# A change to a kernel

A Trainium2 kernel in raw Bass. Each change is traced through the code before it is run; then its result is given, and at the end why.

## The inputs

From the reference program:

~~~python
kernel_name = 'mk_gnn_ffn_d2_gnn_r8_4e0767'
~~~

The reference program's inputs, by name, type and shape:

~~~text
x: float32 [1250, 512]
src: int32 [20000]
dst: int32 [20000]
edge_attr_4: float32 [20000, 4]
edge_attr_8: float32 [20000, 8]
edge_weight: float32 [20000]
L0_gnn_weight: float32 [512, 512]
L0_gnn_bias: float32 [512]
L0_ffn_ln1_g: float32 [512]
L0_ffn_ln1_b: float32 [512]
L0_ffn_wq: float32 [512, 512]
L0_ffn_wk: float32 [512, 512]
L0_ffn_wv: float32 [512, 512]
L0_ffn_wo: float32 [512, 512]
L0_ffn_ln2_g: float32 [512]
L0_ffn_ln2_b: float32 [512]
L0_ffn_wr: float32 [512, 64]
L0_ffn_w1: float32 [64, 512, 256]
L0_ffn_b1: float32 [64, 256]
L0_ffn_w2: float32 [64, 256, 512]
L0_ffn_b2: float32 [64, 512]
L1_gnn_W_up0: float32 [128, 128]
L1_gnn_W_up1: float32 [128, 128]
L1_gnn_W_mlp1: float32 [8, 64]
L1_gnn_W_mlp2: float32 [64, 64]
L1_gnn_W_mlp3: float32 [64, 64]
L1_gnn_W_mlp4: float32 [64, 512]
L1_gnn_W_out0: float32 [256, 128]
L1_gnn_W_out1: float32 [256, 128]
L1_ffn_router_w1: float32 [128, 512]
L1_ffn_router_b1: float32 [128]
L1_ffn_router_w2: float32 [8, 128]
L1_ffn_router_b2: float32 [8]
L1_ffn_norm_s_w: float32 [512]
L1_ffn_norm_s_b: float32 [512]
L1_ffn_norm_t_w: float32 [512]
L1_ffn_norm_t_b: float32 [512]
L1_ffn_sp_in_w: float32 [4, 1536, 512]
L1_ffn_sp_in_b: float32 [4, 1536]
L1_ffn_sp_out_w: float32 [4, 512, 512]
L1_ffn_sp_out_b: float32 [4, 512]
L1_ffn_tq_w: float32 [4, 512, 512]
L1_ffn_tq_b: float32 [4, 512]
L1_ffn_tk_w: float32 [4, 512, 512]
L1_ffn_tk_b: float32 [4, 512]
L1_ffn_tv_w: float32 [4, 512, 512]
L1_ffn_tv_b: float32 [4, 512]
L1_ffn_tp_w: float32 [4, 512, 512]
L1_ffn_tp_b: float32 [4, 512]
L1_ffn_cross_in_w: float32 [1536, 512]
L1_ffn_cross_in_b: float32 [1536]
L1_ffn_cross_out_w: float32 [512, 512]
L1_ffn_cross_out_b: float32 [512]
L1_ffn_norm_mlp_w: float32 [512]
L1_ffn_norm_mlp_b: float32 [512]
L1_ffn_mlp_w1: float32 [2048, 512]
L1_ffn_mlp_b1: float32 [2048]
L1_ffn_mlp_w2: float32 [512, 2048]
L1_ffn_mlp_b2: float32 [512]
~~~

## The kernel

This version passes the check below. Parts that the changes do not touch are left out, as marked.

~~~python
from contextlib import ExitStack, contextmanager
import numpy as np
import concourse.bass as bass
from concourse import mybir
F32 = mybir.dt.float32
BF16 = mybir.dt.bfloat16
I32 = mybir.dt.int32
U32 = mybir.dt.uint32
ALU = mybir.AluOpType
ACT = mybir.ActivationFunctionType
AX = mybir.AxisListType.X
N = 1250
D = 512
TN = 125
NT = N // TN
DC = D // 128
E = 20000
EC = E // TN
TE = 128
NS = (E + NT * (TE - 1)) // TE
# ... lines 21 to 26 left out
ROW = 16
HEADS = 8
HD = D // HEADS
EXPERTS = 64
# ... lines 31 to 37 left out
PCOL = {}
# ... lines 39 to 97 left out
def normalize(nc, c, x, x_out=None, last_out=None, keep=None, targets=(), router=None, counted=False, next_in=None):
    with ExitStack() as ctx:
        sb = lambda name, shape, dt=F32: ctx.enter_context(nc.sbuf_tensor(f"{name}_{nc.next_id()}", shape, dt))
# ... lines 101 to 114 left out
        if router:
# ... lines 116 to 120 left out
            shifts, weight, spread = sb("ro_shifts", [TN, 1]), sb("ro_weight", [TN, NT]), sb("ro_spread", [TN, 128])
# ... lines 122 to 265 left out
def mlp(nc, c, src_t, w1_d, w2_d, b1, b2_d, res, part_d, out_d):
# ... lines 267 to 273 left out
    with ExitStack() as ctx:
        sb = lambda name, shape, dt=F32: ctx.enter_context(nc.sbuf_tensor(f"{name}_{nc.next_id()}", shape, dt))
# ... lines 276 to 282 left out
        part = sb("ml_part", [TN, NT, D])
        b2 = sb("ml_b2", [TN, D])
        ph = ctx.enter_context(nc.psum_tensor(f"ml_ph_{nc.next_id()}", [128, 2, 512], F32))
        py = ctx.enter_context(nc.psum_tensor(f"ml_py_{nc.next_id()}", [128, 6, 512], F32))
        with stage(nc, "w_in0", "w_in1", "parts_in", "with_part", "with_bias", "s_high", "s_low", "w_high", "w_low",
# ... lines 288 to 290 left out
            w_in = (w_in0, w_in1)
# ... lines 292 to 417 left out
def attention(nc, c, q_src, kv_src, out_t, wq_d, wk_d, wv_d, bq_d, bk_d, scratch, causal=False, pick=None, send=None,
# ... lines 419 to 424 left out
    with ExitStack() as ctx:
        new = lambda at: (lambda name, shape, dt=F32: at.enter_context(nc.sbuf_tensor(f"{name}_{nc.next_id()}", shape, dt)))
        sb = new(ctx)
# ... lines 428 to 432 left out
        sb = new(main)
# ... lines 434 to 447 left out
        bank = main.enter_context(nc.psum_tensor(f"at_pb_{nc.next_id()}", [128, 8, 512], F32))
# ... lines 449 to 475 left out
        for ci, (kind, half) in enumerate(parts):
# ... lines 477 to 511 left out
        with stage(nc, "bias_in", "bias_set", "s_high", "s_low", "w_in0", "w_in1", "w_high", "w_low", "summed", "high",
# ... lines 513 to 518 left out
            w_in, kq_in = (w_in0, w_in1), (kq_in0, kq_in1)
# ... lines 520 to 580 left out
            def _(pool):
# ... lines 582 to 593 left out
                def scale(x):
                    j, k = norms[x]
                    lo, hi = CHUNKS[k]
                    pool.wait_ge(inv_in, 32 * (x + 1))
                    pool.wait_ge(added, NT * j + min(4 * k + 4, NT))
                    dst = out_t[:, j, lo:hi].rearrange("q (i p) -> q i p", p=TN)
                    by = inverse_all[:, 0:hi - lo].rearrange("q (p i) -> q i p", p=TN)
                    pool.tensor_tensor(dst, dst, by, ALU.mult).then_inc(scaled, 1)
# ... lines 602 to 881 left out
def attention_by_key(nc, c, q_src, kv_src, out_t, wq_d, wk_d, wv_d, bq_d, bk_d, scratch, pick=None, send=None,
# ... lines 883 to 888 left out
    with ExitStack() as ctx:
        new = lambda at: (lambda name, shape, dt=F32: at.enter_context(nc.sbuf_tensor(f"{name}_{nc.next_id()}", shape, dt)))
        sb = new(ctx)
# ... lines 892 to 894 left out
        sb = new(main)
        RINGS, DEEP = 4, 8
# ... lines 897 to 901 left out
        PASSES = 2 * HEADS
        part = sb("ak_part", [TN, PASSES, 5, 3])
# ... lines 904 to 915 left out
        bank = main.enter_context(nc.psum_tensor(f"ak_pb_{nc.next_id()}", [128, 8, 512], F32))
# ... lines 917 to 941 left out
        for ci, (kind, half) in enumerate(parts):
# ... lines 943 to 950 left out
        before = [max((y for y in range(x) if bank_of[y] == bank_of[x]), default=-1) for x in range(NI)]
# ... lines 952 to 956 left out
        gain = lambda ci: HD ** -0.5 if parts[ci][0] == "q" else 1.0
# ... lines 958 to 964 stand in the diff
        fresh_from = lambda half, x: QUARTERS[0][1] * 2 - QUARTERS[1][0] if half == 1 and x == 0 else 0
        pieces_at = {u: [] for u in range(-LEAD, DUOS + 2)}
        for P in range(PASSES):
            for k in range(15):
                pieces_at[NT // 2 * P - LEAD + k // 3].append((P, k // 3, k % 3))
        sums_at = {NT // 2 * (P + 1) + 1: P for P in range(PASSES)}
        slot_of, sum_slot, user = {}, {}, []
        for u in range(-LEAD, DUOS + 2):
            for x in pieces_at[u]:
                slot_of[x] = len(user)
                user.append(x)
            if u in sums_at:
# ... lines 977 to 983 stand in the diff
        in_pool = {t: n for n, g in enumerate(by_pool) for t in g}
        in_dve = {t: n for n, g in enumerate(by_dve) for t in g}
        with stage(nc, "bias_in", "bias_set", "s_high", "s_low", "w_in0", "w_in1", "w_high", "w_low", "summed", "high",
                   "low", "saved", "first_in", "kq_in0", "kq_in1", "ones_set", "filled", "freed", "max_ready", "row_in",
                   "scored", "exp_done", "pv_done", "pool_added", "dve_added", "sums_out", "o_out", "total_in", "inv_made", "inv_out",
                   "inv_in", "scaled", "last_inv", "last_scaled", "sent", "early_in",
                   "columns_in", *(f"stored{r}" for r in range(RINGS))) as (
                block, bias_in, bias_set, s_high, s_low, w_in0, w_in1, w_high, w_low, summed, high, low, saved,
                first_in, kq_in0, kq_in1, ones_set, filled, freed, max_ready, row_in, scored, exp_done, pv_done,
                pool_added, dve_added, sums_out, o_out, total_in, inv_made, inv_out, inv_in, scaled, last_inv, last_scaled,
                sent, early_in, columns_in, *stored):
            w_in, kq_in = (w_in0, w_in1), (kq_in0, kq_in1)
            again = (2, 4, 6)
            @block.sync
            def _(sp):
                e = sp.value_load(pick, min_val=0, max_val=3) if pick is not None else None
                def load(ci):
                    kind, half = parts[ci]
                    sp.dma_start(w_raw[:, ci % 2, :, :], w_d[kind](e, half)).then_inc(w_in[ci % 2], 16)
                if not ahead:
                    load(0)
                if biased and not ahead:
                    for n, b in enumerate((bq_d, bk_d)):
                        sp.dma_start(bias[:, n, :], b(e)).then_inc(bias_in, 16)
# ... lines 1008 to 1035 left out
                for P in range(PASSES):
# ... lines 1037 to 1042 left out
                    if P % 4 == 0:
# ... lines 1044 to 1049 left out
                        else:
                            sp.wait_ge(scored, 4 * NT * j)
                            sp.wait_ge(early_in, 16)
                            sp.dma_start(w_out.bitcast(F32), wo_d).then_inc(early_in, 16)
                sp.wait_ge(early_in, 32)
                sp.wait_ge(row_in, 80 * PASSES)
# ... lines 1056 to 1058 left out
            def _(pool):
                if send is not None:
                    table_d, sent_rows, slots = send
                def send_to(a, b):
                    for t in range(a, b):
                        pool.indirect_dma_start(table_d, bass.IndirectOffsetOnAxis(ap=slots[:, t:t + 1], axis=0),
                                                sent_rows[:, t, :], None).then_inc(sent, 16)
# ... lines 1066 to 1068 left out
                first = 56 if send is not None else 0
                if send is not None:
# ... lines 1071 to 1074 left out
                    pool.memset(kb[1][h][MAXROW, :].bitcast(F32), 1.0).then_inc(ones_set, 1)
                pool.wait_ge(ones_set, 4)
# ... lines 1077 to 1083 stand in the diff
                    pool.tensor_tensor(dst, dst, inv_rows[64 * h:64 * h + 64, P % 2, cut:2 * w], ALU.mult).then_inc(scaled, 1)
                    pool.wait_ge(scaled, P + 1)
# ... lines 1086 to 1093 stand in the diff
                        w = wide(P % 2)
                        to = acc[:, P % 2, 0, :, 0:w]
                        at = lambda t: p[:, (NT * P + t) % DEEP, :, 0:w]
                        if x:
                            pool.wait_ge(pool_added, x)
                        if n == 0:
                            if P >= 2:
                                pool.wait_ge(filled, sum_slot[P - 2] + 1)
                            pool.tensor_tensor(to, at(tiles[0]), at(tiles[1]), ALU.add).then_inc(pool_added, 1)
                        else:
                            pool.tensor_tensor(to, to, at(tiles[0]), ALU.add).then_inc(pool_added, 1)
# ... lines 1105 to 1112 stand in the diff
            def _(pe):
                def slot_free(k):
# ... lines 1115 to 1122 stand in the diff
                    P, i, n = pieces_at[u][m]
                    j, h, half = P // 4, P // 2 % 2, P % 2
                    k = slot_of[P, i, n]
                    if P % 4 == 0 and i == 0 and n == 0 and j >= 1:
                        pe.wait_ge(kq_in[j % 2], 16 * LOADS * ((j + 1) // 2))
# ... lines 1128 to 1166 left out
                def scores(s):
# ... lines 1168 to 1180 left out
                    keys = slice(TN * t, TN * t + TN)
                    at = lambda x: bank[0:TN, 2 * ((s + 1) % 2) + x, 0:wide(half)]
                    for x in range(2):
                        pe.matmul(at(x), ka[j % 2][h][:, keys], qa[j % 2][h][:, slice(*chunk(half, x))], start=True, stop=False)
                    for x in range(2):
                        ins = pe.matmul(at(x), kb[j % 2][h][0:65, keys], qb[j % 2][h][0:65, slice(*chunk(half, x))],
                                        start=False, stop=True)
                    ins.then_inc(scored, 1)
                def values(s):
                    j, h, half, t = place(s)
# ... lines 1191 to 1197 stand in the diff
                    ins.then_inc(pv_done, 1)
                def sums(P):
                    k, w = sum_slot[P], wide(P % 2)
                    slot_free(k)
                    pe.wait_ge(dve_added, len(by_dve) * (P + 1))
                    pe.wait_ge(pool_added, len(by_pool) * (P + 1))
# ... lines 1204 to 1220 left out
            def _(act):
                def split(ci):
                    if loads_by(ci):
                        act.wait_ge(w_in[ci % 2], loads_by(ci))
                    if ci >= 2:
                        act.wait_ge(summed, begin[ci - 1])
                    act.activation(w_hi[:, ci % 2, :, :], raw(ci), ACT.Copy, scale=gain(ci)).then_inc(w_high, 1)
                def split_src(src, n):
                    act.activation(s_hi[:, :, slice(*CHUNKS[n])], src[:, :, slice(*CHUNKS[n])], ACT.Copy).then_inc(s_high, 1)
# ... lines 1230 to 1234 left out
                for x, (ci, kind, j, n) in enumerate(items):
# ... lines 1236 to 1241 left out
                    if kind == "v":
                        act.activation(v[:, 2 * n:2 * n + 2, 4 * j:4 * j + 4, :],
                                       bank[0:TN, bank_of[x], :].rearrange("p (i h d) -> p i h d", i=2, h=4), ACT.Copy)\
# ... lines 1245 to 1248 left out
                        act.wait_ge(stored[r], stores_by(x, r))
                    act.activation(ring[:, r, 0, 0:m], bank[:, bank_of[x], 0:m], ACT.Identity,
# ... lines 1251 to 1263 stand in the diff
                    act.wait_ge(pv_done, NT * (P + 1))
                    for x in range(2):
                        (a, b), cut = chunk(half, x), fresh_from(half, x)
                        act.activation(out_t[64 * h:64 * h + 64, j, a + cut:b],
                                       bank[64 * x:64 * x + 64, 6 + P % 2, cut:wide(half)], ACT.Copy).then_inc(o_out, 1)
                def take_sums(P):
                    w = wide(P % 2)
                    act.wait_ge(filled, sum_slot[P] + 1)
                    if P >= 2:
                        act.wait_ge(total_in, 32 * (P - 1))
                    act.activation(sums_row[:, P % 2, 0:w], bank[:, 4 + sum_slot[P] % 2, 0:w], ACT.Copy).then_inc(sums_out, 1)
                    act.wait_ge(sums_out, P + 1)
                    for x in range(2):
                        act.dma_start(total[0:w // 4, P, x, :],
                                      sums_row[64 * x:64 * x + 1, P % 2, 0:w].rearrange("o (p i) -> o p i", i=4)).then_inc(total_in, 16)
                def send_inverse(P):
                    w = wide(P % 2)
                    act.wait_ge(inv_made, P + 1)
                    act.dma_start(r_flat[2 * MOSTQ * P:2 * MOSTQ * P + 2 * w].rearrange("(x p i) -> p x i", x=2, i=4),
                                  inv[0:w // 4, P, :, :]).then_inc(inv_out, 16)
                def spread_inverse(P):
                    h, w = P // 2 % 2, wide(P % 2)
                    act.wait_ge(inv_out, 16 * (P + 1))
                    if P >= 2:
                        act.wait_ge(scaled, P - 1)
                    act.dma_start(inv_rows[64 * h:64 * h + 64, P % 2, 0:2 * w],
                                  r_flat[2 * MOSTQ * P:2 * MOSTQ * P + 2 * w].rearrange("(o n) -> o n", o=1).to_broadcast((64, 2 * w)))\
                        .then_inc(inv_in, 16)
                for r in range(RINGS):
                    act.wait_ge(stored[r], stores_by(NI, r))
                for s in range(STEPS):
                    act.wait_ge(scored, s + 1)
                    if s >= DEEP:
                        P, t = divmod(s - DEEP, NT)
                        act.wait_ge(pv_done, s - DEEP + 1)
                        if t in in_pool:
                            act.wait_ge(pool_added, len(by_pool) * P + in_pool[t] + 1)
                        else:
# ... lines 1302 to 1309 stand in the diff
                def split(ci):
                    dve.wait_ge(w_high, ci + 1)
                    dve.scalar_tensor_tensor(w_lo[:, ci % 2, :, :], raw(ci), gain(ci),
                                             w_hi[:, ci % 2, :, :].bitcast(F32), ALU.mult, ALU.subtract).then_inc(w_low, 1)
                def split_src(src, n, done):
                    dve.wait_ge(s_high, done + n + 1)
                    dve.tensor_tensor(s_lo[:, :, slice(*CHUNKS[n])], src[:, :, slice(*CHUNKS[n])], s_hi[:, :, slice(*CHUNKS[n])].bitcast(F32),
                                      ALU.subtract).then_inc(s_low, 1)
                def max_piece(u, m):
# ... lines 1319 to 1323 left out
                    dve.tensor_reduce(part[:, P, i, n:n + 1], bank[0:TN, 4 + k % 2, 0:MAX_CUTS[n][1] - MAX_CUTS[n][0]],
                                      AX, ALU.max, negate=True).then_inc(freed, 1)
                    if (i, n) == (4, 2):
                        dve.wait_ge(freed, pieces_by(k))
                        dve.tensor_reduce(neg[:, P, :], part[:, P, :, :], AX, ALU.min).then_inc(max_ready, 1)
                split_src(q_src, 0, 0)
                split(0)
                if biased:
                    if not ahead:
                        dve.wait_ge(bias_in, 32)
# ... lines 1334 to 1357 left out
                def add(s):
# ... lines 1359 to 1365 left out
                    at = lambda u: p[:, (NT * P + u) % DEEP, :, 0:w]
                    dve.wait_ge(exp_done, s + 1)
                    if n == 0:
                        if P >= 2:
                            dve.wait_ge(filled, sum_slot[P - 2] + 1)
                        dve.tensor_tensor(to, at(by_dve[0][0]), at(t), ALU.add).then_inc(dve_added, 1)
                    else:
                        dve.wait_ge(dve_added, x)
                        dve.tensor_tensor(to, to, at(t), ALU.add).then_inc(dve_added, 1)
                def invert(P):
                    w = wide(P % 2)
                    dve.wait_ge(total_in, 32 * (P + 1))
                    dve.reciprocal(inv[0:w // 4, P, :, :], total[0:w // 4, P, :, :]).then_inc(inv_made, 1)
                def scale(P):
                    j, h, half = P // 4, P // 2 % 2, P % 2
                    w, cut = wide(half), fresh_from(half, 0)
                    dve.wait_ge(inv_in, 16 * (P + 1))
# ... lines 1383 to 1395 stand in the diff
                        dve.tensor_tensor(out_t[64 * h:64 * h + 64, j, a + cut:b],
                                          bank[64 * x:64 * x + 64, 6 + P % 2, cut:w], inverse[64 * x:64 * x + 64, cut:w],
                                          ALU.mult).then_inc(last_scaled, 1)
                for u in range(DUOS + 2):
# ... lines 1400 to 1403 left out
                    max_piece(u, 2)
# ... lines 1405 to 1419 stand in the diff
    w_high, w_low, o_high, o_low = sems
    def high(act):
        for k in range(DC):
            act.activation(w_hi[:, k, :], w[:, k, :], ACT.Copy).then_inc(w_high, 1)
# ... lines 1424 to 1427 left out
    def high_o(act, n):
        a, b = CHUNKS[n]
        for k in range(DC):
            act.activation(o_hi[:, k, a:b], o_t[:, k, a:b], ACT.Identity if bv is not None else ACT.Copy,
# ... lines 1432 to 1451 left out
        sb = lambda name, shape, dt=F32: ctx.enter_context(nc.sbuf_tensor(f"{name}_{nc.next_id()}", shape, dt))
# ... lines 1453 to 1516 left out
def out_features(nc, c, o_t, w, next_in, residual_d=None):
    F32R = mybir.dt.float32r
    with ExitStack() as ctx:
        sb = lambda name, shape, dt=F32: ctx.enter_context(nc.sbuf_tensor(f"{name}_{nc.next_id()}", shape, dt))
# ... lines 1521 to 1573 left out
def load_first(c, w_d, bias_d=(), pick=None):
    def issue(sp, sem):
        e = sp.value_load(pick, min_val=0, max_val=3) if pick is not None else None
        sp.dma_start(c.w_first[:, :, :], w_d(e, 0)).then_inc(sem, 16)
        for n, b in enumerate(bias_d):
            sp.dma_start(c.columns[:, n, :], b(e)).then_inc(sem, 16)
        sp.wait_ge(sem, 16 * (1 + len(bias_d)))
    return issue
# ... lines 1582 to 1590 left out
class Slots:
# ... lines 1592 to 1600 left out
        self.count, self.ntile, self.delta = (new(n, [128, NT]) for n in ("count", "ntile", "delta"))
# ... lines 1602 to 1607 left out
        for to, of in in_two(self.key[:, :], key_d.rearrange("(p t) -> p t", p=TN)):
# ... lines 1609 to 1634 left out
    def starts(self, dve, own):
        run, start, count, count_i, ntile, off = self.run, self.start, self.count, self.count_i, self.ntile, self.off
# ... lines 1637 to 1647 left out
    def ranks(self, dve, own, ps, at, n):
        _, j, m = self.banks[n]
        dve.wait_ge(self.counted, len(self.banks) + n + 1)
        own.mark(dve.tensor_tensor(self.val[:, j:j + m, :].rearrange("p a b -> p (a b)"),
                                   self.run[0:TN, j * EC:(j + m) * EC], ps[0:TN, at + n, 0:m * EC], ALU.add))
# ... lines 1653 to 1657 left out
    def split(self, dve, own):
        own.join()
        own.step(dve.tensor_reduce(self.slot[:, :], self.val[:, :, :].rearrange("p j t -> p t j"), AX, ALU.add))
        own.step(dve.tensor_copy(self.slot_i[:, :], self.slot[:, :]))
# ... lines 1662 to 1669 stand in the diff
    with ExitStack() as ctx:
        sb = lambda name, shape, dt=F32: ctx.enter_context(nc.sbuf_tensor(f"{name}_{nc.next_id()}", shape, dt))
        other, weight = sb("so_other", [TN, EC], I32), sb("so_w", [TN, EC])
        a4, a8 = sb("so_a4", [TN, EC * 4]), sb("so_a8", [TN, EC * 8])
        zero = sb("so_zero", [128, NS1 * ROW])
        base = sb("so_base", [128, NS])
# ... lines 1676 to 1681 stand in the diff
        stats, mv = sb("ln_stats", [TN, NT, 6]), sb("ln_mv", [TN, NT, 2])
        root, shift = sb("ln_root", [TN, NT]), sb("ln_shift", [TN, NT])
        n_t, w, p = sb("pt_nt", [128, 2, DC, TN]), sb("pt_w", [128, DC, D]), sb("pt_y", [TN, 2, D])
        bias = sb("g0_bias", [TN, D])
        got, hot = sb("g0_got", [128, RING, D]), sb("g0_hot", [128, HOT, TN])
        ps = ctx.enter_context(nc.psum_tensor(f"so_ps_{nc.next_id()}", [128, 8, 512], F32))
# ... lines 1688 to 1703 stand in the diff
                for to, of in in_two(other[:, :], edges_in("dst")):
                    sp.dma_start(to, of).then_inc(loaded, 16)
                for to, of in in_two(weight[:, :], edges_in("edge_weight")):
                    sp.dma_start(to, of).then_inc(loaded, 16)
                sp.dma_start(w[:, :, :], a["L0_gnn_weight"].rearrange("(k p) o -> p k o", p=128)).then_inc(w_in, 16)
                sp.dma_start(bias[:, :], a["L0_gnn_bias"].to_broadcast((TN, D))).then_inc(bias_in, 16)
                two.load(sp, a["dst"], key1_in)
                for to, of in in_two(a4[:, :], row3(a["edge_attr_4"])):
                    sp.dma_start(to, of).then_inc(loaded, 16)
                for to, of in in_two(a8[:, :], row3(a["edge_attr_8"])):
                    sp.dma_start(to, of).then_inc(loaded, 16)
# ... lines 1715 to 1722 left out
            def _(pool):
                rows_i = rows1[:, :, :].bitcast(I32)
                pool.memset(zero[:, :], 0.0).then_inc(zeroed, 1)
                pool.wait_ge(loaded, 128)
                pool.wait_ge(key0_in, 32)
                pool.tensor_copy(rows_i[:, :, 0], one.key[:, :]).then_inc(packed1, 1)
                pool.tensor_copy(rows1[:, :, 2], weight[:, :]).then_inc(packed1, 1)
                pool.memset(rows1[:, :, 3], 0.0).then_inc(packed1, 1)
                pool.tensor_copy(rows1[:, :, 4:8], a4[:, :].rearrange("p (t c) -> p t c", c=4)).then_inc(packed1, 1)
                pool.tensor_copy(rows1[:, :, 8:16], a8[:, :].rearrange("p (t c) -> p t c", c=8)).then_inc(packed1, 1)
                pool.wait_ge(bias_in, 16)
# ... lines 1734 to 1747 left out
            def _(pe):
                def turn(i):
                    pe.wait_ge(normed, i + 1)
# ... lines 1751 to 1754 left out
                    ins.then_inc(turned, 1)
# ... lines 1756 to 1766 left out
                pe.wait_ge(w_in, 16)
                turn(0)
                for i in range(FIRST):
                    project(i)
# ... lines 1771 to 1777 stand in the diff
                    if i == 24:
                        two.count_all(pe, c, ps)
# ... lines 1780 to 1786 left out
                    pe.matmul(ps[0:TN, 4 + i % 4, :], hot[:, i % HOT, :], got[:, i % RING, :], start=True, stop=True)\
                        .then_inc(summed, 1)
            @block.scalar
            def _(act):
                for n, h in enumerate((slice(0, NT // 2), slice(NT // 2, NT))):
                    for to, of in in_two(acc[:, h, :], tiles_of(a["x"])[:, h, :]):
                        act.dma_start(to, of).then_inc(x_in[n], 16)
                act.wait_ge(var, 1)
                act.activation(root[:, :], root[:, :], ACT.Sqrt).then_inc(rooted, 1)
                act.wait_ge(shifted, 1)
                def normal(i):
                    act.activation(y[:, i, :], acc[:, i, :], ACT.Identity, bias=shift[:, i:i + 1], scale=root[:, i:i + 1])\
                        .then_inc(normed, 1)
                def keep(i):
                    act.wait_ge(turned, i + 1)
                    if i >= 2:
                        act.wait_ge(p_sum, i - 1)
                    act.activation(n_t[:, i % 2, :, :], ps[:, i % 2, 0:DC * TN].rearrange("p (k n) -> p k n", k=DC), ACT.Copy)\
                        .then_inc(t_copied, 1)
# ... lines 1806 to 1812 stand in the diff
                        keep(i + 1)
                    act.wait_ge(p_sum, i + 1)
# ... lines 1815 to 1820 stand in the diff
                dve.wait_ge(key0_in, 32)
                one.buckets(dve, own, local[:, :])
# ... lines 1823 to 1836 left out
                dve.tensor_scalar(root[:, :], mv[:, :, 1], EPS, None, ALU.add).then_inc(var, 1)
                one.split(dve, own)
                dve.wait_ge(rooted, 1)
                own.step(dve.reciprocal(root[:, :], root[:, :]))
                dve.scalar_tensor_tensor(shift[:, :], mv[:, :, 0], -1.0, root[:, :], ALU.mult, ALU.mult).then_inc(shifted, 1)
                dve.wait_ge(loaded, 128)
                own.mark(dve.tensor_copy(part[:, :], one.part_i[:, :]))
# ... lines 1844 to 1857 stand in the diff
                own.step(dve.tensor_copy(both_i[:, :], ps[:, 4, 0:NS]))
                own.mark(dve.tensor_scalar(near_i[:, :], both_i[:, :], PACK - 1, None, ALU.bitwise_and))
# ... lines 1860 to 1862 left out
                def second(i):
                    if i == 16:
                        dve.wait_ge(key1_in, 32)
                        dve.wait_ge(packed1, 5)
                        two.buckets(dve, own, rows1[:, :, 1])
# ... lines 1868 to 1880 left out
                    if i == 60:
                        two.split(dve, own)
                        dve.scalar_tensor_tensor(slots1[:, :], two.part_i[:, :], float(NS1), two.tile_i[:, :],
                                                 ALU.mult, ALU.add).then_inc(placed, 1)
                    if i == 64:
                        tile_owners(dve, own, c, base, off1, base1, PAIRS)
                for i in range(NS + 4):
# ... lines 1888 to 1893 left out
                    if t >= 0:
                        at = dve.value_load(base0[0:1, t:t + 1], min_val=0, max_val=NT - 1)
# ... lines 1896 to 1906 left out
def route_tokens(nc, c, xn_t, wr_d, b2_d, slot_tok, y_row, gate, part_d, acc, prefetch):
    with ExitStack() as ctx:
        sb = lambda name, shape, dt=F32: ctx.enter_context(nc.sbuf_tensor(f"{name}_{nc.next_id()}", shape, dt))
# ... lines 1910 to 1919 left out
        before = sb("rt_before", [TN, NT, EXPERTS])
# ... lines 1921 to 1925 left out
        spread = sb("rt_spread", [TN, NT, EXPERTS])
        spread_t = sb("rt_spreadt", [EXPERTS, NT, TN])
        part = sb("rt_part", [TN, NT, D])
        ps = ctx.enter_context(nc.psum_tensor(f"rt_ps_{nc.next_id()}", [128, 8, 512], F32))
        turn_bank = (0, 1, 5)
        with stage(nc, "loaded", "own", "logits", "shifted", "exps", "hot_ready", "ranked", "named_ready", "tokens",
# ... lines 1932 to 1988 left out
            def _(dve):
# ... lines 1990 to 2015 left out
                count = lambda n: c.iota[0:TN, 0:n].unsqueeze(1).to_broadcast((TN, NT, n))
# ... lines 2017 to 2060 left out
def run_experts(nc, c, z_d, slot_tok, w1, w2, w1_d, w2_d, y_d):
    XS = 8
    MC = FF // 128
    with ExitStack() as ctx:
        sb = lambda name, shape, dt=F32: ctx.enter_context(nc.sbuf_tensor(f"{name}_{nc.next_id()}", shape, dt))
# ... lines 2066 to 2073 left out
        py = ctx.enter_context(nc.psum_tensor(f"mo_py_{nc.next_id()}", [128, 2, 512], F32))
# ... lines 2075 to 2080 left out
        with stage(nc, "turned", "xt_ready", "h_sum", "h_ready", "y_sum", "y_ready", "y0", "y1",
                   *(f"x{i}" for i in range(XS)), *(f"w{i}" for i in range(SLOTS))) as (
                block, turned, xt_ready, h_sum, h_ready, y_sum, y_ready, y0, y1, *more):
            stores, x_in, w_in = (y0, y1), more[:XS], more[XS:]
# ... lines 2085 to 2142 left out
            def _(act):
                for e in range(EXPERTS + 1):
                    if e < EXPERTS:
# ... lines 2146 to 2148 left out
                        for k in range(DC):
                            ins = act.activation(x_t[:, e % 2, k, 0:CAP], pt[:, e % 2, 128 * k:128 * k + CAP], ACT.Identity,
                                                 bias=c.pcol[:, PCOL["ln2_b"]][:, k:k + 1],
                                                 scale=c.pcol[:, PCOL["ln2_g"]][:, k:k + 1])
# ... lines 2153 to 2179 left out
        sb = lambda name, shape, dt=F32: ctx.enter_context(nc.sbuf_tensor(f"{name}_{nc.next_id()}", shape, dt))
# ... lines 2181 to 2410 left out
def graph_sum1(nc, c, table_d, tile_base, nodes_d, h_d, w4_d, out0_d, out1_d, x):
    F32R = mybir.dt.float32r
    HR, GR, MR, OR, AHEAD = 3, 10, 4, 6, 5
    with ExitStack() as ctx:
        sb = lambda name, shape, dt=F32: ctx.enter_context(nc.sbuf_tensor(f"{name}_{nc.next_id()}", shape, dt))
        acc = sb("g1_acc", [TN, NT, 2 * D])
        wo = sb("g1_wo", [128, 2, 2, 128])
        with ExitStack() as inner:
# ... lines 2419 to 2431 left out
            with stage(nc, "edges_in", "w4_in", "w4_high", "w4_low", "wo_in", "zeroed", "made_plain", "made_hot", "weighed",
# ... lines 2433 to 2504 left out
                def _(act):
# ... lines 2506 to 2508 left out
                    for s in range(NS1 + 2):
# ... lines 2510 to 2524 left out
                        if 0 <= i:
# ... lines 2526 to 2528 left out
                            for m in range(3):
                                ins = act.activation(msg[:, i % MR, 4 + m, :], msg[:, i % MR, 8, :], ACT.Copy,
                                                     scale=edges[:, i, 5 + m:6 + m])
                            ins.then_inc(made_scaled, 1)
                @block.vector
                def _(dve):
# ... lines 2535 to 2538 left out
                    for s in range(NS1 + 6):
# ... lines 2540 to 2567 left out
                        if t >= 0:
                            q, half = t // 2, t % 2
                            at = dve.value_load(tile_base[0:1, q:q + 1], min_val=0, max_val=NT - 1)
# ... lines 2571 to 2628 left out
def program(nc, a, out):
    dram = lambda name, shape, dt=F32: nc.dram_tensor(name, shape, dt, kind="Internal").ap()
# ... lines 2631 to 2633 left out
    with ExitStack() as ctx:
        sb = lambda name, shape, dt=F32: ctx.enter_context(nc.sbuf_tensor(name, shape, dt))
# ... lines 2636 to 2644 left out
        c.iota = sb("iota", [128, 256])
# ... lines 2646 to 2655 left out
        table1 = dram("table1", [128 * NS1, ROW])
        support, x1, z2 = (rows(n) for n in ("support", "x1", "z2"))
        y_moe = dram("y_moe", [EXPERTS, CAP, D])
        scratch = (dram("q_parts", [2, HEADS // 2, 128, N]), dram("k_parts", [2, HEADS // 2, 128, N]),
                   dram("inverse", [3 * HEADS // 2, 2, 4 * TN]), dram("w_out", [128, DC, D]))
        hold = lambda: nc.sbuf_tensor(f"x_sb_{nc.next_id()}", [TN, NT, D], F32, side="right")
        with ExitStack() as layer0:
            s0 = lambda name, shape, dt=F32: layer0.enter_context(nc.sbuf_tensor(name, shape, dt))
            rows1, slots1 = s0("rows1", [TN, EC, ROW]), s0("slots1", [TN, EC], I32)
            with hold() as x_sb:
                first_layer(nc, c, a, support, table1, rows1, slots1, off0, off1, base0, base1, x_sb)
                s_t = s0("s0_t", [128, DC, N])
# ... lines 2668 to 2680 stand in the diff
            y_row, gate = s0("y_row", [TN, 2, NT]), s0("gate", [TN, 2, NT])
            moe = ExitStack()
# ... lines 2683 to 2686 left out
            route_tokens(nc, c, s_t, kview(a["L0_ffn_wr"]), a["L0_ffn_b2"], slot_tok, y_row, gate, x1, x_sb,
# ... lines 2688 to 2691 left out
            h_d = dram("h_edges", [GROUPS, 128, G1E * TE])
            combine_and_edges(nc, c, y_moe, y_row, gate, x_sb, [a["L1_gnn_W_up0"], a["L1_gnn_W_up1"]], nodes,
                              table1, [a[f"L1_gnn_W_mlp{n}"] for n in (1, 2, 3)], h_d)
# ... lines 2695 to 2697 left out
        with ExitStack() as acts:
            s_t = acts.enter_context(nc.sbuf_tensor("s1_t", [128, DC, N], F32))
            keep1 = acts.enter_context(nc.sbuf_tensor("keep1", [TN, 2, NT], F32))
            with nc.sbuf_tensor("t1_t", [128, DC, N], F32) as t_t:
# ... lines 2702 to 2733 left out
def kernel(**inputs):
# ... lines 2735 to 2740 left out
    packed = {"ln1_g": cols(g["L0_ffn_ln1_g"]), "ln1_b": cols(g["L0_ffn_ln1_b"]),
# ... lines 2742 to 2774 left out
~~~

## The check

Each version is built for the chip and then run in the instruction-level simulator with its race detector on. The run must end, and the outputs must be finite and agree with the reference within bounds. A version can fail by a data race, a semaphore race, a deadlock, NaN or inf, wrong values, a read of memory that it has not written, or a refusal by the build. The simulator fills memory that was never written with NaN and refuses most reads of bytes that still belong to an earlier tile. The race detector takes semaphore waits and drains, with what follows from them, as order. Queue order serves between TensorE's matmuls and transposes, except in the row-tile case below; on another engine it does not order a compute instruction's write after an earlier compute instruction's read, whatever the distance. It also counts as data races, when nothing orders them, two engines on one PSUM bank and 32-partition quadrant, reads included; two matmuls from different row tiles of one tiling mode into one bank and quadrant; and two Pool instructions in which different Q7 cores both read or both write the same 16 partitions, the cores being counted from each operand's start partition. A wait on an engine's compute instruction covers its earlier compute instructions. Most reads of SBUF or PSUM bytes last written under another tensor's name are refused, padding included.

## Change 1, to the kernel above

~~~diff
--- before.py
+++ after.py
@@ -958,7 +958,7 @@
         w_out = k_hi_both[:, :, :].rearrange("p h n -> p (h n)")[:, 0:DC * D].rearrange("p (k d) -> p k d", k=DC)
         STEPS = PASSES * NT
         DUOS = STEPS // 2
-        LEAD = 6
+        LEAD = 8
         place = lambda s: (s // NT // 4, s // NT // 2 % 2, s // NT % 2, s % NT)
         chunk = lambda half, x: (QUARTERS[half][0] + x * QUARTERS[half][1], QUARTERS[half][0] + (x + 1) * QUARTERS[half][1])
         wide = lambda half: QUARTERS[half][1]
@@ -977,7 +977,7 @@
                 sum_slot[sums_at[u]] = len(user)
                 user.append(sums_at[u])
         pieces_by = lambda k: sum(1 for x in user[:k + 1] if isinstance(x, tuple))
-        LAST = PASSES - 1
+        DIRECT = PASSES - 3
         by_pool = [(0, 1), (5,)] if send is not None else [(0, 2), (4,), (6,), (8,)]
         rest = [t for t in range(NT) if not any(t in g for g in by_pool)]
         by_dve = [(rest[0], rest[1])] + [(t,) for t in rest[2:]]
@@ -1077,7 +1077,7 @@
                 def scale(P):
                     j, h, half = P // 4, P // 2 % 2, P % 2
                     w, cut = wide(half), fresh_from(half, 0)
-                    pool.wait_ge(pool_added, min(P + 2, PASSES) * len(by_pool))
+                    pool.wait_ge(pool_added, (P + 3) * len(by_pool))
                     pool.wait_ge(inv_in, 16 * (P + 1))
                     pool.wait_ge(o_out, 2 * (P + 1))
                     dst = out_t[64 * h:64 * h + 64, j, QUARTERS[half][0] + cut:QUARTERS[half][0] + 2 * w]
@@ -1086,8 +1086,8 @@
                 many = PASSES * len(by_pool)
                 end = lambda n: first + (EC - first) * n // many
                 for P in range(PASSES):
-                    if P >= 2 and send is None:
-                        scale(P - 2)
+                    if P >= 3 and send is None:
+                        scale(P - 3)
                     for n, tiles in enumerate(by_pool):
                         x = P * len(by_pool) + n
                         pool.wait_ge(exp_done, NT * P + tiles[-1] + 1)
@@ -1105,8 +1105,6 @@
                         if send is not None:
                             send_to(end(x), end(x + 1))
                 pool.wait_ge(pool_added, many)
-                if send is None:
-                    scale(LAST - 1)
                 if send is not None:
                     pool.wait_ge(sent, 16 * EC)
             @block.tensor
@@ -1115,8 +1113,10 @@
                     if k >= 2:
                         if isinstance(user[k - 2], tuple):
                             pe.wait_ge(freed, pieces_by(k - 2))
+                        elif user[k - 2] < DIRECT:
+                            pe.wait_ge(sums_out, user[k - 2] + 1)
                         else:
-                            pe.wait_ge(sums_out, user[k - 2] + 1)
+                            pe.wait_ge(last_inv, user[k - 2] - DIRECT + 1)
                 def max_piece(u, m):
                     if m >= len(pieces_at[u]):
                         return
@@ -1191,7 +1191,10 @@
                     P = s // NT
                     pe.wait_ge(exp_done, s + 1)
                     if t == 0 and P >= 2:
-                        pe.wait_ge(o_out, 2 * (P - 1))
+                        if P - 2 < DIRECT:
+                            pe.wait_ge(o_out, 2 * (P - 1))
+                        else:
+                            pe.wait_ge(last_scaled, 2 * (P - 1 - DIRECT))
                     for x in range(2):
                         ins = pe.matmul(bank[64 * x:64 * x + 64, 6 + P % 2, 0:wide(half)], v[:, t, 2 * j + h, :],
                                         p[:, s % DEEP, x, 0:wide(half)], start=(t == 0), stop=(t == NT - 1))
@@ -1251,13 +1254,13 @@
                                    bias=bias[:, (0 if kind == "q" else 1), j:j + 1]).then_inc(high, 1)
                 def after_exp(s):
                     P, t = divmod(s, NT)
-                    if t == 2 and 1 <= P <= LAST:
+                    if t == 2 and 0 <= P - 1 < DIRECT:
                         take_values(P - 1)
-                    if t == 3 and 1 <= P <= LAST:
+                    if t == 3 and 0 <= P - 1 < DIRECT:
                         take_sums(P - 1)
-                    if t == 8 and 1 <= P <= LAST:
-                        send_inverse(P - 1)
-                    if t == 1 and 2 <= P <= LAST + 1:
+                    if t == 2 and 0 <= P - 2 < DIRECT:
+                        send_inverse(P - 2)
+                    if t == 7 and 0 <= P - 2 < DIRECT:
                         spread_inverse(P - 2)
                 def take_values(P):
                     j, h, half = P // 4, P // 2 % 2, P % 2
@@ -1302,8 +1305,6 @@
                             act.wait_ge(dve_added, len(by_dve) * P + in_dve[t] + 1)
                     b, w = 2 * ((s + 1) % 2), wide(s // NT % 2)
                     act.activation(p[:, s % DEEP, :, 0:w], bank[0:TN, b:b + 2, 0:w], ACT.Exp).then_inc(exp_done, 1)
-                    after_exp(s)
-                for s in range(STEPS, STEPS + 12):
                     after_exp(s)
             @block.vector
             def _(dve):
@@ -1383,13 +1384,14 @@
                     dve.wait_ge(o_out, 2 * (P + 1))
                     dst = out_t[64 * h:64 * h + 64, j, QUARTERS[half][0] + cut:QUARTERS[half][0] + 2 * w]
                     dve.tensor_tensor(dst, dst, inv_rows[64 * h:64 * h + 64, P % 2, cut:2 * w], ALU.mult).then_inc(scaled, 1)
-                def scale_last():
-                    P = LAST
+                def scale_now(P):
                     j, h, half = P // 4, P // 2 % 2, P % 2
-                    k, w = sum_slot[P], wide(half)
+                    k, w, n = sum_slot[P], wide(half), P - DIRECT
                     dve.wait_ge(filled, k + 1)
+                    if n:
+                        dve.wait_ge(last_scaled, 2 * n)
                     dve.reciprocal(inverse[:, 0:w], bank[:, 4 + k % 2, 0:w]).then_inc(last_inv, 1)
-                    dve.wait_ge(last_inv, 1)
+                    dve.wait_ge(last_inv, n + 1)
                     dve.wait_ge(pv_done, NT * (P + 1))
                     for x in range(2):
                         (a, b), cut = chunk(half, x), fresh_from(half, x)
@@ -1405,15 +1407,14 @@
                     if 1 <= u <= DUOS:
                         add(2 * u - 1)
                     P, n = divmod(u, NT // 2)
-                    if n == 3 and 1 <= P <= LAST:
-                        invert(P - 1)
-                    if send is not None and n == 2 and 2 <= P <= LAST:
-                        scale(P - 2)
-                scale_last()
-                if send is not None:
-                    scale(LAST - 1)
-                dve.wait_ge(scaled, LAST)
-                dve.wait_ge(last_scaled, 2)
+                    if n == 0 and 0 <= P - 2 < DIRECT:
+                        invert(P - 2)
+                    if send is not None and n == 2 and 0 <= P - 3 < DIRECT:
+                        scale(P - 3)
+                    if u in sums_at and sums_at[u] >= DIRECT:
+                        scale_now(sums_at[u])
+                dve.wait_ge(scaled, DIRECT)
+                dve.wait_ge(last_scaled, 2 * (PASSES - DIRECT))
         main.close()
         after(w_out.bitcast(F32))
 def split_out(nc, o_t, o_hi, o_lo, w, w_hi, w_lo, bv, sems):
@@ -1662,8 +1663,10 @@
         own.mark(dve.tensor_scalar(self.part_i[:, :], self.slot_i[:, :], TE - 1, None, ALU.bitwise_and))
         own.mark(dve.tensor_scalar(self.tile_i[:, :], self.slot_i[:, :], TE.bit_length() - 1, None, ALU.arith_shift_right))
         own.join()
-HOT = 16
+HOT = 10
 SORT = 12
+SOME = 4
+assert EC % SOME == 0 and SORT % SOME == 0
 PACK = 128
 assert N * PACK < 2 ** 24 and TN <= PACK
 def first_layer(nc, c, a, support_d, table1_d, rows1, slots1, off0, off1, base0, base1, acc):
@@ -1676,6 +1679,7 @@
         packed, local = sb("so_packed", [TN, EC]), sb("so_local", [TN, EC])
         part, tile = sb("so_part", [TN, EC]), sb("so_tile", [TN, EC])
         to_part, to_tile = sb("so_topart", [TN, SORT, TE]), sb("so_totile", [TN, SORT, 2, NS])
+        only = sb("so_only", [TN, SORT, NS], BF16)
         both_i, near_i, ids = (sb(f"so_{n}", [128, NS], I32) for n in ("bothi", "neari", "ids"))
         near, by = sb("so_near", [128, NS]), sb("so_by", [128, NS])
         y = sb("ln_y", [TN, NT, D])
@@ -1688,16 +1692,16 @@
         row3 = lambda d: d.rearrange("(p t) c -> p (t c)", p=TN)
         edges_in = lambda name: a[name].rearrange("(p t) -> p t", p=TN)
         with stage(nc, "key0_in", "key1_in", "loaded", "own", "hot0", "counted0", "hot1", "counted1", "taken_counts", "packed1", "zeroed", "filled",
-                   "placed", "ready", "sorted", "x_in0", "x_in1", "w_in", "bias_in", "var", "rooted", "shifted", "normed", "turned",
+                   "placed", "ready", "sorted", "x_in0", "x_in1", "w_in", "bias_in", "var", "rooted", "shifted", "normed", "turned", "chosen", "weighed",
                    "t_copied", "p_sum", "p_out", "stored0", "stored1", "biased", "decoded", "hot_ready", "summed", "added",
                    *(f"got{i}" for i in range(RING))) as (
                 block, key0_in, key1_in, loaded, own_s, hot0, counted0, hot1, counted1, taken_counts, packed1, zeroed, filled,
-                placed, ready, sorted_, x_in0, x_in1, w_in, bias_in, var, rooted, shifted, normed, turned,
+                placed, ready, sorted_, x_in0, x_in1, w_in, bias_in, var, rooted, shifted, normed, turned, chosen, weighed,
                 t_copied, p_sum, p_out, stored0, stored1, biased, decoded, hot_ready, summed, added, *got_in):
             x_in, stored = (x_in0, x_in1), (stored0, stored1)
             one = Slots(sb, own_s, counted0, hot0, "0", off0, NS, TE)
             two = Slots(sb, own_s, counted1, hot1, "1", off1, NS1, 2 * TE)
-            FIRST = 3
+            FIRST, AHEAD = 3, 6
             @block.sync
             def _(sp):
                 one.load(sp, a["src"], key0_in)
@@ -1771,7 +1775,8 @@
                 for t in range(EC):
                     if t % 8 == 7 and FIRST + t // 8 < NT:
                         project(FIRST + t // 8)
-                    pe.wait_ge(ready, t + 1)
+                    pe.wait_ge(ready, t // SOME + 1)
+                    pe.wait_ge(weighed, t + 1)
                     pe.matmul(ps[:, 4, 0:2 * NS], to_part[:, t % SORT, :], to_tile[:, t % SORT, :, :].rearrange("p a b -> p (a b)"),
                               start=(t == 0), stop=(t == EC - 1)).then_inc(sorted_, 1)
                 for i in range(NS):
@@ -1806,7 +1811,7 @@
                 normal(0)
                 normal(1)
                 keep(0)
-                for i in range(NT):
+                def projected(i):
                     if i + 2 < NT:
                         normal(i + 2)
                     if i + 1 < NT:
@@ -1815,6 +1820,19 @@
                     if i >= 2:
                         act.wait_ge(stored[i % 2], 32 * (i // 2))
                     act.activation(p[:, i % 2, :], ps[0:TN, 2 + i % 2, :], ACT.Copy).then_inc(p_out, 1)
+                def weigh(t):
+                    act.wait_ge(chosen, t // SOME + 1)
+                    if t >= SORT:
+                        act.wait_ge(sorted_, t - SORT + 1)
+                    act.activation(to_tile[:, t % SORT, 1, :], only[:, t % SORT, :], ACT.Copy, scale=weight[:, t:t + 1]).then_inc(weighed, 1)
+                for i in range(FIRST):
+                    projected(i)
+                act.wait_ge(loaded, 128)
+                for t in range(-AHEAD, EC):
+                    if t >= 0 and t % 8 == 7 and FIRST + t // 8 < NT:
+                        projected(FIRST + t // 8)
+                    if t + AHEAD < EC:
+                        weigh(t + AHEAD)
             @block.vector
             def _(dve):
                 own = Chain(dve, own_s)
@@ -1844,14 +1862,16 @@
                 own.mark(dve.tensor_copy(tile[:, :], one.tile_i[:, :]))
                 own.step(dve.tensor_copy(packed[:, :], other[:, :]))
                 own.step(dve.scalar_tensor_tensor(packed[:, :], packed[:, :], float(PACK), local[:, :], ALU.mult, ALU.add))
-                for t in range(EC):
+                for t in range(0, EC, SOME):
+                    at = slice(t % SORT, t % SORT + SOME)
+                    spread = lambda v, n: v[:, t:t + SOME].unsqueeze(2).to_broadcast((TN, SOME, n))
+                    count = lambda n: c.iota[0:TN, 0:n].unsqueeze(1).to_broadcast((TN, SOME, n))
                     if t >= SORT:
-                        dve.wait_ge(sorted_, t - SORT + 1)
-                    dve.tensor_scalar(to_part[:, t % SORT, :], c.iota[0:TN, 0:TE], part[:, t:t + 1], None, ALU.is_equal)
-                    for n, value in enumerate((packed, weight)):
-                        ins = dve.tensor_scalar(to_tile[:, t % SORT, n, :], c.iota[0:TN, 0:NS], tile[:, t:t + 1], value[:, t:t + 1],
-                                                ALU.is_equal, ALU.mult)
-                    ins.then_inc(ready, 1)
+                        dve.wait_ge(sorted_, t - SORT + SOME)
+                    dve.tensor_tensor(only[:, at, :], count(NS), spread(tile, NS), ALU.is_equal).then_inc(chosen, 1)
+                    dve.tensor_tensor(to_part[:, at, :], count(TE), spread(part, TE), ALU.is_equal)
+                    dve.wait_ge(chosen, t // SOME + 1)
+                    dve.tensor_tensor(to_tile[:, at, 0, :], only[:, at, :], spread(packed, NS), ALU.mult).then_inc(ready, 1)
                 tile_owners(dve, own, c, base, off0, base0, NS)
                 dve.wait_ge(sorted_, EC)
                 own.mark(dve.tensor_copy(by[:, :], ps[:, 4, NS:2 * NS]))
@@ -2668,13 +2688,13 @@
                 keep0 = s0("keep0", [TN, 2, NT])
                 halves = [lambda e, half, w=a[f"L0_ffn_w{n}"]: kview(w)[:, :, 256 * half:256 * half + 256] for n in "qkv"]
                 normalize(nc, c, x_sb, x_out=x1, keep=keep0, targets=[(s_t, col("ln1_g"), col("ln1_b"))],
-                          next_in=load_first(c, halves[0]))
+                          next_in=load_first(c, halves[1]))
             late0, late1 = ExitStack(), ExitStack()
             late = [None, None]
             def out0(wo):
                 late[0] = late0.enter_context(hold())
                 out_tokens(nc, c, s_t, wo, late[0], x1, keep0)
-            attention_by_key(nc, c, s_t, s_t, s_t, *halves, None, None, scratch, send=(table1, rows1, slots1),
+            attention(nc, c, s_t, s_t, s_t, *halves, None, None, scratch, send=(table1, rows1, slots1),
                       early=lambda e: kview(a["L0_ffn_wo"]), after=out0, ahead=True)
             x_sb = late[0]
             normalize(nc, c, x_sb, last_out=z2, counted=True, targets=[(s_t, col("ln2_g"), col("ln2_b"))])
~~~

### Trace

1. Hunks in order.
- `LEAD` 6 to 8: `pieces_at`, banks 4/5.
- `LAST` becomes `DIRECT = PASSES - 3` = 13.
- Pool `scale` runs three passes late (`inv_in`, `o_out`, `scaled`); its tail call goes.
- `slot_free` and `values` use `last_inv` and `last_scaled` for passes 13 to 15.
- `after_exp` moves send and spread of the inverse; the 12 extra trips go.
- DVE `scale_now` covers three passes; `invert` moves to n == 0.
- First layer: `HOT` 10, new `only`, DVE builds four tiles at once, ACT writes the weight half (`chosen`, `weighed`).
- Layer 0 calls `attention`, with `halves[1]` preloaded.

2. LEAD. NT = 10, PASSES = 16, DUOS = 80. Pieces of P sit at u = 5P-8 to 5P-4: P=0 at -8..-4, P=8 at 32..36, P=15 at 67..71. Sums of P sit at 5P+6, the last at 81, inside `range(-LEAD, DUOS + 2)`. P=8 needs head block 2. The lines deciding that load are partly left out; the visible `scored` wait is at 4*NT*j, so a load behind 40 scores (u about 20) precedes u=32. `part[:, P, ...]` is per pass, so an earlier write overwrites nothing.

3. Banks 4/5. Can a sum of pass 13 or later be overwritten early? Its reader is `dve.reciprocal(...).then_inc(last_inv, 1)`, and slot k+2 waits `user[k-2] - DIRECT + 1`: 1 for pass 13, 2 for pass 14. Sum 15 reuses sum 13's bank after `last_inv` 1. The three pieces of u=71 precede sum 13 and are freed by DVE before `scale_now(13)`. No cycle appears.

4. Banks 6/7. Pass 15 reuses bank 7 of pass 13. At P=15, PE waits `last_scaled` 2*(15-1-13) = 2, both multiplies of pass 13. Pass 14 follows pass 12 with `o_out` 26, which ACT gives near s=132. `inverse` is rewritten only after `last_scaled` 2n. Final waits are 13 scales and 6 multiplies; Pool loops P=3..15 run scales 0..12, so both totals are reached.

5. `total_in`. `invert(P-2)` waits 32*(P-1); could take_sums(P-1) supply those increments? At s=10P+2 ACT runs `send_inverse(P-2)`, waiting `inv_made` P-1, which DVE gives after its `total_in` wait. Only at s=10P+3 does ACT issue the next two DMAs. Ordered. Deadlock is also absent: invert runs at u=5P, before sums(P-1) at u=5P+1, and needs only the sums DMA of s=10P-7.

6. `inv_in`. Spread of Q is issued at s=10(Q+2)+7, and Pool reads it in scale(Q) at the start of pass Q+3. First trips: spread(0) at s=27, spread(1) at s=37; scale(0) at Pool pass 3 waits `inv_in` 16. Is spread(1) issued only after that wait? `if P >= 2` skips the `scaled` wait for P=1. `wait_ge(inv_out, 32)` concerns the DRAM store, not the first spread.
What ACT learns of Pool: exp(37) checks s-8 = 29, t=9, a DVE tile. Exp(36) checks t=8 of pass 2, giving `pool_added` 12. Scale(0) comes after those twelve adds, so it is not covered. The thirteenth add, which lies behind scale(0), is first required at s=38, one step too late.

7. Other paths for the same trip. take_sums(2) at s=33 waits on sums(2), which itself waits `pool_added` 12: the same bound. send_inverse(1) depends on DVE and `total_in`. DVE adds wait on ACT and `filled`. take_values(2) depends on `pv_done`. None passes through scale(0). Thus 8 increments of spread(0) and 8 of spread(1) can together satisfy `inv_in` 16.
Middle trip: spread(5) at s=77 waits `scaled` 4, that is scale(3), while scale(4) may still await `inv_in` 80 from spread(4). Same overlap. Last trip: spread(12) at s=147 waits `scaled` 11, covering scale(10) but not scale(11).

8. The old order differed. Spread(P-2) ran at s=10P+1, after exp(10P) had required tile t=2 of pass P-1; that add is behind scale(P-3) on Pool, which had waited for the previous spread. The change removes this cover. The Trainium skill's DMA page says two DMAs in flight on one semaphore can meet a wait early, and that completion is not FIFO per issuing engine; so issue from one ACT queue does not close it. The data slots `inv_rows[P % 2]` do alternate and `scaled` protects their reuse; the semaphore is single.

9. Whether this path is used: Pool scale runs only for `send is None`. Layer 0, the visible sending caller, now uses `attention`; layer 1's call lines are left out, but the function and its `pick` loads remain.

10. First layer. EC=160, NS=166. At t=12 DVE waits `sorted_` 4, so slots 0..3 are free; at t=156 it waits 148. PE waits `ready` and `weighed`, so sorted order also covers ACT's read of `only`. `chosen` precedes both readers of `only`. ACT writes half 1 and DVE half 0. At ACT t=7 tiles to 12 are weighed before `projected(3)`; PE before project(3) needs only seven. No cycle in visible lines. `only` holds 0 and 1, exact in BF16, and products go out as F32.

11. Space: `only` adds 12*166*2 = 3984 bytes, `hot` loses 6*500 = 3000, so +984; the total cannot be formed. The body of `attention` deciding `early`, `after`, `ahead` and which weight comes first is left out.

12. Weighing: data, PSUM and sort orders close. The remaining break is `inv_in`, where a Pool wait can be met by increments of two spread DMAs, on every trip of the by-key attention without send. The forecast is a semaphore race; the reservation is the unprinted call.

Verdict before the run: it fails with a semaphore race (chance of passing: 39 in 100).

### Result

The version failed with a semaphore race.

~~~text
SemaphoreRace: Activation (I-35800) increments semaphore 130:inv_in_32438 from 16 to 32 and is not ordered after Pool (I-32799)'s wait for it >= 16, which can be met by Activation (I-35747) (incremented it to 16) and also by this update: on hardware the wait may pass after either.
~~~

## Trying a fix

Step 6 found it: `inv_in` 130's increment from 16 to 32 is `spread_inverse(1)`, unordered against Pool's wait for 16 in `scale(0)`. A repair must put each spread after the preceding scale's wait. One `scaled` wait does this and subsumes the slot wait.

~~~diff
--- before.py
+++ after.py
@@ -1288,6 +1288,6 @@
                     h, w = P // 2 % 2, wide(P % 2)
                     act.wait_ge(inv_out, 16 * (P + 1))
-                    if P >= 2:
-                        act.wait_ge(scaled, P - 1)
+                    if P >= 1:
+                        act.wait_ge(scaled, P)
                     act.dma_start(inv_rows[64 * h:64 * h + 64, P % 2, 0:2 * w],
                                   r_flat[2 * MOSTQ * P:2 * MOSTQ * P + 2 * w].rearrange("(o n) -> o n", o=1).to_broadcast((64, 2 * w)))\
~~~

`scaled` P comes from `scale(P - 1)`, behind its `inv_in` wait, so spread P cannot feed that wait. At s=10P+27 the wait needs Pool's scale at the start of pass P+2, which needs adds through pass P+1, the spread at s=10P+17 and `o_out` 2P, all from earlier ACT steps. No cycle follows, and no semaphore or space is added. A hidden fault in left-out row or load waits under `LEAD` 8 remains the main risk. Chance of passing: 80 in 100.

The patched version passed the check.

The run confirms that spread P, held behind `scaled` P, no longer races; the patched version was not run on a chip. The patch cures the fault but adds more order than the data need: the old slot wait for `inv_rows` asked only for `scaled` P - 1, so spread P can no longer overlap scale(P - 1). One `inv_in` semaphore per parity of P would keep that overlap. The try's "must" is therefore too strict: even with the single semaphore it would be enough for ACT to wait for `inv_in` 16P before spread P, which orders its increments after those that scale(P - 1)'s wait counts. No run tested the first layer's hunks alone.

## Why change 1 failed

The deciding rule behind the message: an increment that could also meet a wait must be ordered after it, or after the increments that the wait counted. Before the change, exp(10P-2) already required the Pool add of tiles 0 and 2 of pass P-1, queued behind scale(P-3), before spread(P-2) ran. The Trainium skill's DMA page says two DMAs in flight on one semaphore can fill a count before the first has landed; scale(0) could then read stale `inv_rows`, so a chip can be harmed (not run).

The trace in hindsight. The forecast was right, and by the real cause. Step 6 decided it, step 7 closed the other paths and step 8 named the lost cover; only its exp(10P) does not exist for the last old spread (P = 16), where exp(158) gives the same cover. Step 12 is false in "on every trip": spread(Q+1) exists only for Q = 0 to 11, so scale(12) has no later spread and 12 of 13 trips are exposed. Step 9 rested on the left-out layer 1 call; the message's Pool wait settles that this path is built. Steps 2, 3, 10 and 11 lean partly on left-out lines; the patched version's pass suggests that no other fault in them trips the check.

To carry over. When a change moves DMA issues relative to the waits that consume their shared semaphore, check on the first, middle and last trips that each later issue is ordered after the earlier wait or after the increments that the wait counts, including trips where a guard such as `if P >= 2` skips the slot wait.
